# A change to a kernel

A Trainium2 kernel in Tile. Each change is traced through the code before it is run; then its result is given, and at the end why.

## The inputs

From the reference program:

~~~python
kernel_name = 'mk_gnn_preln_d1_gnn_r8_07dfc9'
def setup_inputs(seed: int=0):
    np.random.seed(seed)
    _w = jnp.asarray
    def _rec_inputs():
        import jax
        import jax.numpy as jnp
        _gk = jax.random.key(seed)
        x = -8.776e-05 + 1 * jax.random.normal(jax.random.fold_in(_gk, 1), (2500, 256), jnp.float32)
        src = jax.random.randint(jax.random.fold_in(_gk, 2), (80000,), 0, 2500, jnp.int32)
        dst = jax.random.randint(jax.random.fold_in(_gk, 3), (80000,), 0, 2500, jnp.int32)
        _o = jnp.argsort(dst, stable=True)
        src = src[_o]
        dst = dst[_o]
        return (x, src, dst)
    x, src, dst = _rec_inputs()
    def _L0_gnn_setup():
        import jax, jax.numpy as jnp
        import numpy as np
        N = 2500
        E = 40000
        DIN = 256
        DOUT = 256
        L = 3
        def _edge_conv(x, src, dst, W, b):
            xi = x[dst]
            xj = x[src]
            m = jnp.concatenate([xi, xj - xi], axis=-1) @ W + b
            s = jax.ops.segment_sum(m, dst, num_segments=N)
            cnt = jax.ops.segment_sum(jnp.ones((dst.shape[0],), m.dtype), dst, num_segments=N)
            return s / jnp.maximum(cnt, 1.0)[:, None]
        key = jax.random.key(seed)
        ks = jax.random.split(key, 4 + 2 * L)
        x = jax.random.normal(ks[0], (N, DIN), dtype=jnp.float32)
        edge_index = jax.random.randint(ks[1], (2, E), 0, N, dtype=jnp.int64)
        scale = 0.05
        inp = {'x': x, 'edge_index': edge_index}
        din = DIN
        for l in range(L):
            inp[f'W{l}'] = jax.random.normal(ks[2 + l], (2 * din, DOUT), dtype=jnp.float32) * scale
            inp[f'b{l}'] = jnp.zeros((DOUT,), dtype=jnp.float32)
            din = DOUT
        cat_dim = DIN + L * DOUT
        inp['Wf'] = jax.random.normal(ks[2 + L], (cat_dim, DOUT), dtype=jnp.float32) * scale
        inp['bf'] = jnp.zeros((DOUT,), dtype=jnp.float32)
        return inp
    _L0_gnn_all = _L0_gnn_setup()
    _L0_gnn_in = {k: v for k, v in _L0_gnn_all.items() if k in ('W0', 'b0', 'W1', 'b1', 'W2', 'b2', 'Wf', 'bf')}
    del _L0_gnn_all
    return {'x': x, 'src': src, 'dst': dst, 'L0_gnn_W0': _L0_gnn_in['W0'], 'L0_gnn_b0': _L0_gnn_in['b0'], 'L0_gnn_W1': _L0_gnn_in['W1'], 'L0_gnn_b1': _L0_gnn_in['b1'], 'L0_gnn_W2': _L0_gnn_in['W2'], 'L0_gnn_b2': _L0_gnn_in['b2'], 'L0_gnn_Wf': _L0_gnn_in['Wf'], 'L0_gnn_bf': _L0_gnn_in['bf']}
~~~

## The kernel

This version passes the check below. Parts that the changes do not touch are left out, as marked.

~~~python
from contextlib import ExitStack
import concourse.bass as bass
import concourse.tile as tile
from concourse import mybir
from concourse.masks import make_identity
from concourse._compat import with_exitstack
F32 = mybir.dt.float32
I32 = mybir.dt.int32
AF = mybir.ActivationFunctionType
OP = mybir.AluOpType
PSUM = bass.MemoryType.PSUM
DRAM = bass.MemoryType.DRAM
@with_exitstack
def general(ctx: ExitStack, tc: tile.TileContext, x, src, dst, Ws, bs, Wf, bf, out):
    nc = tc.nc
    P = 128
    N, D = x.shape
    E = src.shape[0]
    NT = (N + P - 1) // P
    NP = NT * P
    LAST = N - (NT - 1) * P
    L = len(Ws)
    DC = D // P
    NCH = E // P
    J = 5
    NB = NCH // J
    EB = J * P
    G = 512
    NG = NP // G
    TG = G // P
    KL = 5
    CELLS = NP * NP
    BIG = 4096.0
    assert E == NCH * P and NCH == NB * J and NP % G == 0 and NT % KL == 0 and EB < BIG
    assert CELLS + EB < 2 ** 24
    const = ctx.enter_context(tc.tile_pool(name="const", bufs=1))
    dram = ctx.enter_context(tc.tile_pool(name="dram", bufs=1, space=DRAM))
    ps_big = ctx.enter_context(tc.tile_pool(name="ps_big", bufs=2, space=PSUM))
    ps_one = ctx.enter_context(tc.tile_pool(name="ps_one", bufs=1, space=PSUM))
    ps_mix = ctx.enter_context(tc.tile_pool(name="ps_mix", bufs=2, space=PSUM))
    work = ctx.enter_context(tc.tile_pool(name="work", bufs=2))
    at = dram.tile([CELLS + EB, 1], F32, name="at")
    build = ctx.enter_context(ExitStack())
    bpool = build.enter_context(tc.tile_pool(name="build", bufs=1))
    bwork = build.enter_context(tc.tile_pool(name="bwork", bufs=3))
    src_i = bpool.tile([P, NCH], I32, name="src_i")
    dst_i = bpool.tile([P, NCH], I32, name="dst_i")
    nc.sync.dma_start(src_i, src.rearrange("(p c) -> p c", p=P))
    nc.scalar.dma_start(dst_i, dst.rearrange("(p c) -> p c", p=P))
    ZW = 5120
    zeros = bpool.tile([P, ZW], F32, name="zeros")
# ... lines 52 to 56 left out
    ident = const.tile([P, P], F32, name="ident")
    make_identity(nc, ident)
    ones = const.tile([P, 1], F32, name="ones")
    nc.vector.memset(ones, 1.0)
    acc = const.tile([P, NT, D], F32, name="acc")
# ... lines 62 to 67 left out
    def row_of(v, name):
        t = const.tile([P, D], F32, name=name)
        nc.scalar.dma_start(t, bass.AP(tensor=v.tensor, offset=v.offset, ap=[[0, P], [1, D]]))
        return t
    wf_sb = const.tile([P, (L + 1) * DC, D], F32, name="wf_sb")
    nc.scalar.dma_start(wf_sb, Wf.rearrange("(c p) d -> p c d", p=P))
    bf_sb = row_of(bf, "bf_sb")
    w_sb, b_sb = [], []
    for l in range(L):
        w = const.tile([P, 2 * DC, D], F32, name=f"w{l}")
        nc.scalar.dma_start(w, Ws[l].rearrange("(c p) d -> p c d", p=P))
        w_sb.append(w)
        b_sb.append(row_of(bs[l], f"b{l}"))
    order = bpool.tile([P, EB], I32, name="order")
    nc.gpsimd.iota(order, pattern=[[1, EB]], base=0, channel_multiplier=-1)
    spare_i = bpool.tile([P, J], I32, name="spare_i")
    nc.gpsimd.iota(spare_i, pattern=[[P, J]], base=CELLS, channel_multiplier=1)
    spare = bpool.tile([P, J], F32, name="spare")
    nc.vector.tensor_copy(spare, spare_i)
    weight = bpool.tile([P, J, EB], F32, name="weight")
# ... lines 88 to 90 left out
    key = bpool.tile([P, NCH], F32, name="key")
    nc.vector.scalar_tensor_tensor(key, src_i, float(NP), dst_i, op0=OP.mult, op1=OP.add)
    past = bpool.tile([P, NB, J], F32, name="past")
# ... lines 94 to 97 left out
    def behind(d):
        for o in latest:
            tc.add_manual_dep(d.ins, o.ins.name,
                              mybir.DependencyInfo(mybir.DependencyClass.Sync, mybir.DependencyReason.DATA),
                              reason="the same cells")
    def count_block(b):
        row = ps_big.tile([P, 2, G], F32, name="big").rearrange("p a n -> p (a n)")
# ... lines 105 to 107 left out
        found = bwork.tile([P, J], F32, name="found")
        for j in range(J):
            c = b * J + j
            junk = bwork.tile([P, EB], F32, name="junk", bufs=1)
            nc.vector.scalar_tensor_tensor(junk, row[:, :EB], key[:, c:c + 1], weight[:, j, :],
                                           op0=OP.is_equal, op1=OP.mult, accum_out=found[:, j:j + 1])
        cell = bwork.tile([P, J], F32, name="cell")
        nc.vector.scalar_tensor_tensor(cell, found, BIG, past[:, b, :], op0=OP.is_lt, op1=OP.mult)
        cell_i = bwork.tile([P, J], I32, name="cell_i")
        nc.vector.tensor_add(cell_i, cell, spare)
        adds = []
        for j in range(J):
# ... lines 120 to 124 left out
            behind(d)
            adds.append(d)
        latest[:] = adds
    h = [const.tile([P, NT, D], F32, name=f"h{i}") for i in range(2)]
    hT = const.tile([P, DC, NP], F32, name="hT")
    def take(l, t):
        ht = h[l % 2][:, t, :]
        pt = ps_one.tile([P, DC, P], F32, name="pt")
# ... lines 133 to 135 left out
        pf = ps_one.tile([P, D], F32, name="pf")
# ... lines 137 to 140 left out
        if l == L:
            n = P if t < NT - 1 else LAST
            nc.scalar.dma_start(out[t * P:t * P + n, :], acc[:n, t, :])
    def normalize(t):
        stats = work.tile([P, 6], F32, name="stats")
        nc.vector.bn_stats(stats, acc[:, t, :])
        mv = work.tile([P, 2], F32, name="mv")
        nc.vector.bn_aggr(mv, stats)
        rs = work.tile([P, 1], F32, name="rs")
# ... lines 150 to 152 left out
        n = work.tile([P, D], F32, name="n")
# ... lines 154 to 156 left out
    wd = [const.tile([P, DC, D], F32, name=f"wd{l}") for l in range(L)]
# ... lines 158 to 167 left out
    stream = ctx.enter_context(tc.tile_pool(name="stream", bufs=4))
    some = const.tile([P, NT], F32, name="some")
    share = const.tile([P, NT], F32, name="share")
    def group(l, g):
        hl, hn = h[l % 2], h[(l + 1) % 2]
        pa = ps_big.tile([P, 2, G], F32, name="big")
        if l == 0:
            total = work.tile([P, G], F32, name="total")
        for q in range(0, NT, KL):
            a = stream.tile([P, KL, G], F32, name="a")
            behind(nc.sync.dma_start(a, counts[:, q:q + KL, g * G:(g + 1) * G]))
            for k in range(q, q + KL):
# ... lines 180 to 182 left out
                if l == 0:
                    if k == 0:
                        nc.vector.tensor_copy(total, a[:, 0, :])
                    else:
                        nc.vector.tensor_add(total, total, a[:, k - q, :])
        agg = work.tile([P, DC, G], F32, name="agg")
        nc.vector.tensor_copy(agg[:, 0, :], pa[:, 0, :])
        nc.scalar.copy(agg[:, 1, :], pa[:, 1, :])
        if l == 0:
            pc = ps_one.tile([P, D], F32, name="pf")
# ... lines 193 to 198 left out
        for s in range(TG):
            t = g * TG + s
            pm = ps_mix.tile([P, 2, D], F32, name="pm")
# ... lines 202 to 207 left out
            m = work.tile([P, D], F32, name="m")
# ... lines 209 to 217 left out
class InOrder:
    def __init__(self, tc, engine):
        self.tc, self.engine = tc, engine
    def __getattr__(self, name):
        call = getattr(self.engine, name)
        def ordered(*args, **kwargs):
            return self.tc.keep_in_program_order(call(*args, **kwargs))
        return ordered
DONE = object()
def run(it):
    for _ in it:
        pass
def weave(one, n_one, two, n_two):
    i = j = 0
    while one is not None or two is not None:
        if two is None or (one is not None and i * n_two <= j * n_one):
            if next(one, DONE) is DONE:
                one = None
            i += 1
        else:
            if next(two, DONE) is DONE:
                two = None
            j += 1
def chain(*its):
    for it in its:
        yield from it
@with_exitstack
def by_windows(ctx: ExitStack, tc: tile.TileContext, x, src, dst, Ws, bs, Wf, bf, out, missing):
    nc = tc.nc
    PE, DVE, ACT, POOL, SP = nc.tensor, nc.vector, nc.scalar, nc.gpsimd, nc.sync
    PEo, DVEo, POOLo, ACTo, SPo = (InOrder(tc, e) for e in (PE, DVE, POOL, ACT, SP))
    P = 128
    N, D = x.shape
    E = src.shape[0]
    NT = (N + P - 1) // P
    NP = NT * P
    LAST = N - (NT - 1) * P
    L = len(Ws)
    DC = D // P
    R = E // P
    W = 6
    CH = 2
    S = 8
    CAP = CH * P
    SKIP = 2
    FEW = 112
    EDGES = 56
    SUMS = 8
    PAIRS = 4
    NW = (N - FEW) // W
    NV = NW * W
    WG = (NW + P - 1) // P
    IN_LAST = NW - (WG - 1) * P
    NONE = NP - 1
    NB = NT * W
    N1 = NT * (W - SKIP)
    BW = 4
    TURN = 3
    REP = 2
    AHEAD = 4
    GWS = []
    while sum(GWS) < NW:
        GWS.append(min(80, NW - sum(GWS)))
    G = max(GWS) * W
    GS = 480
    NG = len(GWS)
    Q = NT // 2
    BY_TURNS = [k for b in range(0, NT, 5) for i in (0, 1) for k in range(b + i, b + 5, 2)]
    assert NT == 2 * Q
    PAD = 96
    assert W <= S - 2 and NT * S <= 256
    MORE = 4 - R % 4
    HR = (R + MORE) // 2
# ... lines 291 to 293 left out
    const = ctx.enter_context(tc.tile_pool(name="const", bufs=1))
    dram = ctx.enter_context(tc.tile_pool(name="wdram", bufs=1, space=DRAM))
    wpool = ctx.enter_context(tc.tile_pool(name="wpool", bufs=2))
    first_layer = ctx.enter_context(ExitStack())
    early = first_layer.enter_context(tc.tile_pool(name="early", bufs=1))
    hot = first_layer.enter_context(tc.tile_pool(name="hot", bufs=2))
    head = [ctx.enter_context(ExitStack()) for _ in range(2)]
    ps_z = head[0].enter_context(tc.tile_pool(name="ps_z", bufs=4, space=PSUM, side="right"))
    ps_t = head[1].enter_context(tc.tile_pool(name="ps_t", bufs=2, space=PSUM))
    ps = [head[1].enter_context(tc.tile_pool(name="ps_c", bufs=2, space=PSUM))]
    def bank():
        return ps[-1].tile([P, 512], F32, name="bank")
    acc = const.tile([P, NT, D], F32, name="acc")
    hT = const.tile([P, DC, NP], F32, name="hT")
    zh = const.tile([P, 2, Q * D + 32], F32R, name="zh")
    zl = const.tile([P, 2, Q * D + 32], F32R, name="zl")
    key_m = early.tile([P, NW, CH, REP], BF16, name="key_m")
    key_n = early.tile([P, NW, CH, REP], BF16, name="key_n")
    away = early.tile([P, WG, CAP], BF16, name="away")
    cnt = early.tile([P, NP], BF16, name="cnt")
    share = const.tile([P, NT], F32, name="share")
    brow = const.tile([P, 2, D], F32, name="brow")
    bf_sb = const.tile([P, D], F32, name="bf_sb")
    ones = const.tile([P, 1], F32, name="ones")
    ones_b = const.tile([1, 1], BF16, name="ones_b")
    ident_b = const.tile([P, P], BF16, name="ident_b")
    iota_m = const.tile([P, P], BF16, name="iota_m")
    iota_n = const.tile([P, NB], BF16, name="iota_n")
    deg = const.tile([P, WG, W], F32, name="deg")
    gsum = const.tile([P, WG, W + 2], F32, name="gsum")
    nc_ = const.tile([P, W + 2], F32, name="nc_")
    deg_b = const.tile([P, WG, W], BF16, name="deg_b")
    lim = const.tile([P, WG], F32, name="lim")
    below = const.tile([P, WG], F32, name="below")
    const.tile([P, 16], F32, name="between")
    z_dram = [dram.tile([NP, D], F32, name=f"z_dram{l}") for l in range(L)]
    who = const.tile([P, EDGES], I32, name="who")
    sums0 = const.tile([P, SUMS, D], F32, name="sums0")
    sums = const.tile([P, 2, D], F32, name="sums")
    only = const.tile([P, FEW], F32, name="only")
    cnt_few = const.tile([P, FEW], F32R, name="cnt_few")
    mine = const.tile([P, W], F32, name="mine")
    most = const.tile([P, 1], F32, name="most")
# ... lines 337 to 339 left out
    b_dram = [dram.tile([P, Q, 3, GS], BF16, name=f"b_dram{i}") for i in range(len(pairs))]
    r_dram = [dram.tile([P, Q, GS], F32, name=f"r_dram{i}") for i in range(len(pairs))]
    a_dram = dram.tile([P, NT, GS], BF16, name="a_dram")
    apools = [first_layer.enter_context(tc.tile_pool(name="apool0", bufs=1))]
    pre = ctx.enter_context(ExitStack())
    pp = pre.enter_context(tc.tile_pool(name="pre", bufs=1))
    pw = pre.enter_context(tc.tile_pool(name="prework", bufs=2))
    shift = pp.tile([P, P + 1], F32, name="shift")
    ident = shift[:, :P]
    def tile_of(z, t):
        return z[:, t % 2, t // 2 * D:(t // 2 + 1) * D]
    def pair_of(z, q):
        return z[:, :, q * D:(q + 1) * D]
    dst_rows = dst.rearrange("(p c) -> p c", p=P)
    dst_i = pp.tile([P, R], I32, name="dst_i")
# ... lines 355 to 357 left out
    def load_x(queue, a, b):
        queue.dma_start(acc[:, a:min(b, NT - 1), :], xr[:, a:min(b, NT - 1), :])
        if b == NT:
            queue.dma_start(acc[:LAST, NT - 1, :], x[(NT - 1) * P:N, :])
# ... lines 362 to 367 left out
    def load_wb(l, queue=SP):
        ws[l] = wpool.tile([P, DC, D], F32, name="wt"), wpool.tile([P, DC, D], F32, name="wb", bufs=1)
        queue.dma_start(ws[l][1], Ws[l][D:2 * D, :].rearrange("(c p) d -> p c d", p=P))
    def load_wt(l, queue=SP):
        queue.dma_start(ws[l][0], Ws[l][0:D, :].rearrange("(c p) d -> p c d", p=P))
    def load_wf(l, queue=SP):
        wfs[l] = wpool.tile([P, DC, D], F32, name="wf", bufs=1)
        queue.dma_start(wfs[l], Wf[l * D:(l + 1) * D, :].rearrange("(c p) d -> p c d", p=P))
# ... lines 376 to 379 left out
    lim_i = pp.tile([P, WG], I32, name="lim_i")
# ... lines 381 to 383 left out
    limr_i = pp.tile([P, WG * P], I32, name="limr_i")
    POOLo.iota(limr_i[:, :NW], pattern=[[W, NW]], base=FEW, channel_multiplier=0)
    POOLo.iota(limr_i[:, NW:], pattern=[[1, WG * P - NW]], base=0, channel_multiplier=0)
    row_i = pp.tile([P, MORE], I32, name="row_i")
    POOLo.iota(row_i, pattern=[[0, MORE]], base=-P, channel_multiplier=1)
    make_identity(nc, ident)
    im_i = pp.tile([P, NT * S], I32, name="im_i")
# ... lines 391 to 393 left out
    nc_i = pp.tile([P, W + 2], I32, name="nc_i")
    POOL.iota(nc_i, pattern=[[-1, W + 2]], base=0, channel_multiplier=0)
    def load_b(l, queue=SP):
        queue.dma_start(brow[PAD:PAD + 1, l % 2, :], bs[l].rearrange("(o d) -> o d", o=1))
# ... lines 398 to 411 left out
    warm = pp.tile([P, 1], F32, name="warm")
    ACTo.activation(warm, ones, AF.Sqrt)
    idle = pp.tile([P, 512], BF16, name="idle")
    DVE.memset(idle, 0.0)
    cold = [0]
    def keep_warm(n):
        cold[0] = n
    def warmed(to):
        for _ in range(cold[0]):
            PEo.matmul(to, idle[:, :P], idle, start=True, stop=True)
        cold[0] = 0
        return to
    limr = pp.tile([P, WG * P], F32, name="limr")
    first = pp.tile([P, 1], F32, name="first")
    after = pp.tile([P, 1], F32, name="after")
    behind = pp.tile([P, WG * P], F32, name="behind")
    pick = pp.tile([P, WG * P], F32R, name="pick")
    dst_r = pp.tile([P, R + MORE], F32R, name="dst_r")
    base = pp.tile([P, 2, WG], F32, name="base")
    unlim = pp.tile([P, WG], F32, name="unlim")
    start_f = pp.tile([P, WG], F32, name="start_f")
    start_i = pp.tile([P, WG], I32, name="start_i")
# ... lines 434 to 436 left out
    longer = [dram.tile([E + CAP, 1], I32, name=f"longer{i}") for i in range(2)]
    rest = pp.tile([1, 2, CAP], I32, name="rest")
    def lengthen():
        for i, of in enumerate((src, dst)):
            DVEo.memset(rest[:, i, :], -i)
            SPo.dma_start(longer[i][0:E, :].rearrange("(p c) o -> p (c o)", p=16),
                          of.rearrange("(p c) -> p c", p=16))
            SPo.dma_start(longer[i][E:, :].rearrange("(p c) o -> p (c o)", p=1), rest[:, i, :])
    def small_numbers():
        DVEo.tensor_copy(iota_m, im_i[:, :P])
        DVEo.tensor_copy(iota_n.rearrange("p (c t) -> p t c", c=W), im_i.rearrange("p (t c) -> p t c", c=S)[:, :, 1:W + 1])
        DVEo.tensor_copy(nc_, nc_i)
    def limits():
        DVEo.tensor_copy(lim, lim_i)
        DVEo.tensor_copy(limr, limr_i)
        DVEo.tensor_scalar(below, lim, -1.0, None, op0=OP.add)
        DVEo.tensor_scalar(unlim, lim, -1.0, 0.5, op0=OP.mult, op1=OP.add)
        DVEo.tensor_scalar(after, row_i[:, 0:1], -1.0, float(2 ** 20), op0=OP.is_ge, op1=OP.mult)
        DVEo.tensor_copy(dst_r[:, :MORE], row_i)
    def find_first():
        DVEo.tensor_copy(first, dst_i[:, 0:1])
        DVEo.memset(first[0:1], -1.0)
    ahead = []
    def find_next():
        ahead.append(warmed(bank()))
        PEo.matmul(ahead[0][:, 0:1], shift[:, 1:], first, start=True, stop=True)
    def find_rows():
        DVEo.tensor_add(after, ahead[0][:, 0:1], after)
        DVEo.tensor_scalar(behind, limr, after, None, op0=OP.is_gt)
        DVEo.scalar_tensor_tensor(pick, limr, first, behind, op0=OP.is_gt, op1=OP.subtract)
    row = pp.tile([P, WG], F32, name="row")
    picked = {}
    def pick_half(i, o):
        pr = picked[i, o] = warmed(bank())
        PEo.matmul(pr[:, :HR], pick[:, i * P:(i + 1) * P], dst_r[:, o * HR:(o + 1) * HR], start=True, stop=True)
    def count_half(i, o):
        pr = picked.pop((i, o))
        junk = pp.tile([P, HR], BF16, name="junk1")
        ACTo.activation(junk, pr[:, :HR], AF.Sign, bias=unlim[:, i:i + 1], accum_out=base[:, o, i:i + 1])
        if o == 0:
            ACTo.copy(row[:, i:i + 1], pr[:, 0:1])
    def search(i, j):
        sl = slice(i, j)
        DVEo.tensor_add(base[:, 0, sl], base[:, 0, sl], base[:, 1, sl])
        DVEo.tensor_scalar(start_f[:, sl], row[:, sl], float(R), float(HR + P * R - MORE), op0=OP.mult, op1=OP.add)
        DVEo.scalar_tensor_tensor(start_f[:, sl], base[:, 0, sl], -0.5, start_f[:, sl], op0=OP.mult, op1=OP.add)
        n = min(j, WG - 1)
        DVEo.tensor_scalar(start_i[:, i:n], start_f[:, i:n], 0.0, float(E - CAP), op0=OP.max, op1=OP.min)
        if j == WG:
            DVEo.tensor_scalar(start_i[:, n:], start_f[:, n:], 0.0, float(E), op0=OP.max, op1=OP.min)
    def get_edges(i):
        es = pp.tile([P, CAP], I32, name=f"es{i}")
        ed = pp.tile([P, CAP], I32, name=f"ed{i}")
        for t, of in ((ed, dst_e), (es, src_e)) if i < WG - 1 else ((ed, longer[1]), (es, longer[0])):
            POOLo.indirect_dma_start(
                out=t, out_offset=None, in_=of,
                in_offset=bass.IndirectOffsetOnAxis(ap=start_i[:, i:i + 1], axis=0))
        edges[i] = es, ed
    parts = {}
    def key_parts(i):
        es, ed = edges[i]
        lo_i = pw.tile([P, CAP], I32, name="lo_i")
        DVEo.tensor_scalar(lo_i, es, P - 1, None, op0=OP.bitwise_and)
        DVEo.tensor_scalar(away[:, i, :], ed, below[:, i:i + 1], 0.0, op0=OP.subtract, op1=OP.max)
        DVEo.scalar_tensor_tensor(away[:, i, P:], away[:, i, P:], float(SKIP + 1), away[:, i, P:],
                                  op0=OP.is_ge, op1=OP.mult)
        parts[i] = [lo_i]
    def few_edges():
        es, ed = edges[WG - 1]
        own = pp.tile([P, EDGES], I32, name="own")
        POOLo.tensor_scalar(who, es[:, :EDGES], -NONE, None, op0=OP.add)
        POOLo.tensor_scalar(own, away[:, WG - 1, :EDGES], 1.0, None, op0=OP.is_equal)
        POOLo.tensor_tensor(who, who, own, op=OP.mult)
        POOLo.tensor_scalar(who, who, NONE, None, op0=OP.add)
    def key_low(i):
        km = pw.tile([P, CAP], F32, name="km")
        ACTo.copy(km, parts[i][0])
        parts[i][0] = km
    def key_high(i):
        es = edges[i][0]
        hi_i = es if i < WG - 1 else pp.tile([P, CAP], I32, name="hi_i")
        DVEo.tensor_scalar(hi_i, es, ~(P - 1), 4, op0=OP.bitwise_and, op1=OP.logical_shift_right)
        kn = pw.tile([P, CAP], F32, name="kn")
        DVEo.scalar_tensor_tensor(kn, away[:, i, :], float(W + 1), hi_i, op0=OP.min, op1=OP.add)
        parts[i].append(kn)
    def key_turn(i):
        pt = bank()
        for q, k in enumerate(parts[i]):
            for j in range(CH):
                PEo.transpose(pt[:, q * CAP + j * P:q * CAP + (j + 1) * P], k[:, j * P:(j + 1) * P], ident)
        parts[i] = pt
    def key_copy(i, q):
        n = min(P, NW - i * P)
        to = (key_m, key_n)[q]
        ACTo.copy(to[:, i * P:i * P + n, :, :].rearrange("p n j r -> p j n r"),
                  parts[i][:, q * CAP:(q + 1) * CAP].rearrange("p (j n) -> p j n", j=CH)[:, :, :n]
                  .unsqueeze(3).to_broadcast([P, CH, n, REP]))
    def degrees(i):
        for q in range(W + 2):
            junk = hot.tile([P, CAP], BF16, name="junk2")
# ... lines 537 to 545 left out
        for w0 in range(0, min(P, NW - i * P), P // 2):
            n = min(P // 2, NW - i * P - w0)
            pc = bank()
            for c in range(W):
                PEo.matmul(pc[:, :n * W].rearrange("p (w c) -> p w c", c=W)[:, :, c],
# ... lines 551 to 554 left out
        if i == WG - 1:
            pc = bank()
            PEo.matmul(pc[:, :FEW], deg_b[:, i, 0:1].to_broadcast([P, P]), ident_b[:, IN_LAST:IN_LAST + FEW],
                       start=True, stop=True)
# ... lines 559 to 561 left out
    def shares():
        cnt_n = bank()
        for t in range(NT):
            PEo.matmul(cnt_n[:, t:t + 1], cnt[0:1, t * P:(t + 1) * P], ones_b, start=True, stop=True)
        found = hot.tile([P, 1], F32, name="found")
        last = deg[:, WG - 1, :]
        DVEo.scalar_tensor_tensor(last, last, most, mine, op0=OP.min, op1=OP.mult)
        DVEo.reduce_sum(found, deg.rearrange("p i c -> p (i c)"), axis=mybir.AxisListType.X)
        pf = bank()
        PEo.matmul(pf[0:1, 0:1], found, ones, start=True, stop=True)
        DVEo.tensor_scalar(missing, pf[0:1, 0:1], float(E), None, op0=OP.not_equal)
        yield
        some = hot.tile([P, NT], F32, name="some")
# ... lines 575 to 579 left out
    mv = pp.tile([P, NT, 2], F32, name="mv")
    rs = pp.tile([P, NT], F32, name="rs")
    off = pp.tile([P, NT], F32, name="off")
    def stats(q):
        t0, t1 = 2 * q, 2 * q + 2
        sts = {}
        for t in range(t0, t1 + 1):
            if t < t1:
                sts[t] = pw.tile([P, 6], F32, name="st", bufs=3)
                DVEo.bn_stats(sts[t], acc[:, t, :])
            if t > t0:
                DVEo.bn_aggr(mv[:, t - 1, :], sts[t - 1])
    def spread(q, p):
        DVEo.tensor_scalar(rs[:, 2 * q:2 * p], mv[:, 2 * q:2 * p, 1], 1e-5, None, op0=OP.add)
    def roots(q, p):
        ACTo.activation(rs[:, 2 * q:2 * p], rs[:, 2 * q:2 * p], AF.Sqrt)
    def scales(q, p):
        t0, t1 = 2 * q, 2 * p
        DVEo.reciprocal(rs[:, t0:t1], rs[:, t0:t1])
        DVEo.scalar_tensor_tensor(off[:, t0:t1], mv[:, t0:t1, 0], -1.0, rs[:, t0:t1], op0=OP.mult, op1=OP.mult)
    def normalize(q):
        for t in (2 * q, 2 * q + 1):
            h = acc[:, t, :]
            if q >= 2:
                POOLo.tensor_scalar(h, h, rs[:, t:t + 1], off[:, t:t + 1], op0=OP.mult, op1=OP.add)
            else:
                ACTo.activation(h, h, AF.Identity, bias=off[:, t:t + 1], scale=rs[:, t:t + 1])
    turned, pz = {}, {}
    def turn(q):
        pt = turned[q] = warmed(ps_t.tile([P, 512], F32, name="turned"))
        for i in range(2):
            for c in range(DC):
                PEo.transpose(pt[:, i * D + c * P:i * D + (c + 1) * P], acc[:, 2 * q + i, c * P:(c + 1) * P], ident)
    def take_turned(q):
        ACTo.activation(hT[:, :, 2 * q * P:(2 * q + 2) * P].rearrange("p c (i n) -> p i c n", i=2),
                        turned.pop(q).rearrange("p (i c n) -> p i c n", i=2, c=DC), AF.Relu)
    def product(q, w):
        to = pz[q, w is wfs[0]] = warmed(ps_z.tile([P, DC * D], F32, name="pz"))
        for i in range(2):
            t = 2 * q + i
            for c in range(DC):
                PEo.matmul(to[:, i * D:(i + 1) * D], hT[:, c, t * P:(t + 1) * P], w[:, c, :],
                           start=(c == 0), stop=(c == DC - 1))
    zf0 = pp.tile([P, D], F32, name="zf0")
    def with_b():
        DVEo.tensor_add(zf0, pz[Q - 1, False][:, D:], brow[:, 0, :])
    def split_high(q):
        t, p = 2 * q, pz[q, False]
        if q == Q - 1:
            ACTo.copy(tile_of(zh, t), p[:, :D])
            ACTo.copy(tile_of(zh, t + 1), zf0)
        else:
            ACTo.copy(pair_of(zh, q), p.rearrange("p (i d) -> p i d", i=2))
    def split_low(q):
        t, p = 2 * q, pz.pop((q, False))
        if q == Q - 1:
            DVEo.tensor_sub(tile_of(zl, t), p[:, :D], tile_of(zh, t).bitcast(F32))
            DVEo.tensor_sub(tile_of(zl, t + 1), zf0, tile_of(zh, t + 1).bitcast(F32))
        else:
            DVEo.tensor_sub(pair_of(zl, q), p.rearrange("p (i d) -> p i d", i=2), pair_of(zh, q).bitcast(F32))
    def first_final(q):
        ACTo.copy(acc[:, 2 * q:2 * q + 2, :], pz.pop((q, True)).rearrange("p (i d) -> p i d", i=2))
    def add_rest(a, b):
        DVEo.tensor_add(acc[:, a:b, :], acc[:, a:b, :], bf_sb.unsqueeze(1).to_broadcast([P, b - a, D]))
        full = min(b, NT - 1)
        POOLo.dma_start(acc[:, a:full, :], xr[:, a:full, :], accum_op=OP.add)
        if b == NT:
            POOLo.dma_start(acc[:LAST, NT - 1, :], x[(NT - 1) * P:N, :], accum_op=OP.add)
    def final(l, *ts):
        po = bank()
        for i, t in enumerate(ts):
            for c in range(DC):
                PEo.matmul(po[:, i * D:(i + 1) * D], hT[:, c, t * P:(t + 1) * P], wfs[l][:, c, :],
                           start=(c == 0), stop=(c == DC - 1))
        for i, t in enumerate(ts):
            DVEo.scalar_tensor_tensor(acc[:, t, :], po[:, i * D:(i + 1) * D], share[:, t:t + 1], acc[:, t, :],
                                      op0=OP.mult, op1=OP.add)
            if l == L:
                n = P if t < NT - 1 else LAST
                SPo.dma_start(out[t * P:t * P + n, :], acc[:n, t, :])
    def group_of(g):
        return FEW + sum(GWS[:g]) * W, GWS[g] * W
    def touched(g):
        c0, n = group_of(g)
        return [t for t in range(NT) if (t + 1) * P > c0 and t * P < c0 + n]
    def new_a(g):
        return apools[g % 2].tile([P, NT, GS], F32R, name="a")
    windows = [(g, s, min(BW, GWS[g] - s)) for g in range(NG) for s in range(0, GWS[g], BW)]
    ones_of = {}
    def compare(b):
        if b >= len(windows):
            return
        g, s, nb = windows[b]
        w0 = sum(GWS[:g]) + s
        one_m = hot.tile([P, BW * CH, P], BF16, name="one_m", bufs=AHEAD)
        one_n = hot.tile([P, BW, NB + N1], BF16, name="one_n", bufs=AHEAD)
# ... lines 676 to 685 left out
    def counts(b):
        _, s, nb = windows[b]
        one_m, one_n = ones_of.pop(b)
        pb = counted[b] = bank()
        for w in range(nb):
            PEo.matmul(pb[:, w * NB:(w + 1) * NB], one_m[:, w * CH, :], one_n[:, w, :NB], start=True, stop=False)
            PEo.matmul(pb[:, (w + 1) * NB - N1:(w + 1) * NB], one_m[:, w * CH + 1, :], one_n[:, w, NB:],
                       start=False, stop=True)
    def take_counts(b, a):
        _, s, nb = windows[b]
        ACTo.copy(
            a[:, :, s * W:(s + nb) * W].rearrange("p t (w c) -> p t w c", c=W),
            counted.pop(b)[:, :nb * NB].rearrange("p (w c t) -> p t w c", w=nb, c=W))
    def build(g, a):
        bs = [b for b in range(len(windows)) if windows[b][0] == g]
        for i in range(0, len(bs), TURN):
            for b in bs[i:i + TURN]:
                counts(b)
            for b in bs[i:i + TURN]:
                take_counts(b, a)
            for b in bs[i:i + TURN]:
                compare(b + AHEAD)
            yield
    def finish(g, a):
        c0, n = group_of(g)
        if n < GS:
            DVEo.memset(a[:, :, n:].bitcast(F32), 0.0)
        ACTo.copy(a[PAD:PAD + 1, NT - 1, :n], cnt[PAD:PAD + 1, c0:c0 + n])
        gathered(GATHERED[g])
        store_a(g, a)
        yield
# ... lines 717 to 735 left out
    def by_count(g):
        c0, n = group_of(g) if g < NG else (0, FEW)
        for o in range(DC):
            DVEo.tensor_mul(hT[:, o, c0:c0 + n], hT[:, o, c0:c0 + n], cnt[:, c0:c0 + n])
    def keep_nodes(l, a, b):
        to = z_dram[l][a * P:b * P, :].rearrange("(q i p) d -> p i q d", i=2, p=P)
        ways = [(slice(0, 2), 0)] if b - a == 2 else [(i, slice(None)) for i in range(2)]
        def tiles_of(z):
            return z[:, :, a // 2 * D:b // 2 * D].bitcast(F32).rearrange("p i (q d) -> p i q d", d=D)
        for i, q in ways:
            SPo.dma_start(to[:, i, q, :], tiles_of(zh)[:, i, q, :])
        yield
        for i, q in ways:
            POOLo.dma_start(to[:, i, q, :], tiles_of(zl)[:, i, q, :], accum_op=OP.add)
    def gather(l):
        for e in range(EDGES):
            POOLo.indirect_dma_start(
                out=sums0[:, e % SUMS, :], out_offset=None, in_=z_dram[l][:, :],
                in_offset=bass.IndirectOffsetOnAxis(ap=who[:, e:e + 1], axis=0),
                **({"compute_op": OP.add} if e >= SUMS else {}))
            yield
    first_gather = [None, 0]
    def gathered(n):
        if first_gather[0] is None:
            first_gather[0] = gather(0)
        while first_gather[1] < n:
            next(first_gather[0], None)
            first_gather[1] += 1
    def add_sums(sums, n):
        while n > 1:
            n //= 2
            DVEo.tensor_add(sums[:, :n, :], sums[:, :n, :], sums[:, n:2 * n, :])
    taken = [0]
    def room():
        taken[0] += 2
        i = taken[0] % SUMS
        return sums0[:, i:i + 2, :]
    def gather_pairs(l):
        got = []
        for k in range(EDGES // 2 + PAIRS - 1):
# ... lines 776 to 779 left out
            if k < EDGES // 2:
                two = room()
                got.append(two)
                for i in range(2):
                    d = POOLo.indirect_dma_start(
                        out=two[:, i, :], out_offset=None, in_=z_dram[l][:, :],
                        in_offset=bass.IndirectOffsetOnAxis(ap=who[:, 2 * k + i:2 * k + i + 1], axis=0))
                    if k >= PAIRS and i == 0:
                        tc.add_manual_dep(d.ins, unit[0].ins.name, mybir.DependencyInfo(
# ... lines 789 to 792 left out
    def few_start(l):
        few_banks[:] = bank(), bank()
        for o, pa in enumerate(few_banks):
            for c in range(DC):
                PEo.matmul(pa[:, :FEW], ws[l][0][:, c, o * P:(o + 1) * P], hT[:, c, :FEW], start=(c == 0), stop=False)
            for z in (zh, zl):
                PEo.matmul(pa[:, :FEW], tile_of(z, NT - 1)[:, o * P:(o + 1) * P], cnt_few, start=False, stop=False)
    def few_end(sums):
        for o, pa in enumerate(few_banks):
            PEo.matmul(pa[:, :FEW], sums[:, 0, o * P:(o + 1) * P], only, start=False, stop=True)
            ACTo.activation(hT[:, o, :FEW], pa[:, :FEW], AF.Relu)
    unit = [None]
    def layer(l, g, a, own, PE=PE, ACT=ACT):
        c0, n = group_of(g)
        pa = ps_agg.tile([P, DC, 512], F32, name="pa")
# ... lines 808 to 812 left out
        for kind, i in units:
            last.update({o: (kind, i, o) for o in (range(DC) if kind == 0 else ways[i][:1])})
        for kind, i in units:
            if kind == 0:
                for o in range(DC):
                    for z in (zh, zl):
                        unit[0] = PE.matmul(pa[:, o, :n], tile_of(z, i)[:, o * P:(o + 1) * P], a[:, i, :n],
                                            start=(i == 0 and z is zh),
                                            stop=(z is zl and last[o] == (kind, i, o)))
            else:
                o, c = ways[i]
                unit[0] = PE.matmul(pa[:, o, :n], ws[l][0][:, c, o * P:(o + 1) * P], hT[:, c, c0:c0 + n],
                                    start=False, stop=(last[o] == (kind, i, o)))
            yield
        ACT.activation(hT[:, :, c0:c0 + n], pa[:, :, :n], AF.Relu)
    groups = [(0, 1), (1, 2), (2, 4), (4, 6), (6, 8), (8, Q)]
    a = new_a(0)
    kept = [keep_nodes(0, i, j) for i, j in ((0, 4), (10, 16), (16, NT), (4, 8), (8, 10))]
    acts = {
        "lim": limits, "first": find_first, "next": find_next, "pick": find_rows,
        "long": lengthen,
        "dstr": lambda: ACTo.copy(dst_r[:, MORE:], dst_i),
        "pk": lambda i: pick_half(i // 10, i % 10), "sg": lambda i: count_half(i // 10, i % 10),
        "se": lambda i: search(*((0, 1), (1, WG))[i]), "ge": get_edges,
        "ix": few_edges, "ka": key_parts, "km": key_low, "kb": key_high, "kt": key_turn,
        "k1": lambda i: key_copy(i, 0), "k2": lambda i: key_copy(i, 1),
        "io": small_numbers, "ws": lambda: DVEo.tensor_sub(ws[0][0], ws[0][0], ws[0][1]),
        "st": stats, "rs": lambda g: spread(*groups[g]), "sq": lambda g: roots(*groups[g]),
        "sc": lambda g: scales(*groups[g]), "N": normalize, "T": turn, "R": take_turned,
        "Z": lambda q: product(q, ws[0][1]), "V": lambda q: with_b(), "H": split_high, "L": split_low,
        "F": lambda q: product(q, wfs[0]), "G": first_final,
        "X": lambda i: next(kept[i]), "Y": lambda i: next(kept[i], None),
        "B": compare, "C": counts, "E": lambda b: take_counts(b, a),
        "warm": keep_warm,
    }
    order = """
        long warm8 lim io first next dstr st0 rs0 sq0 sc0 warm12 N0 pick pk00 sg00 pk01 sg01 st1 T0 pk11 R0 st4 rs1 sq1 pk30 se0
        sg11 sc1 Z0 pk20 N1 st5 sg30 ge0 T1 st6 R1 rs3 F0 sg20 pk21 sq3 st7 pk10 H0 F1 rs4 st3 sq4 sc4 G0 st9
        sc3 L0 sg21 N6 pk31 ka0 kb0 Z1 N5 st8 N7 G1 T6 rs5 sg10 sg31 km0 T5 se1 kt0 R6 H1 st2 F6 sq5 sc5 k10 k20
        rs2 Z6 ge1 L1 T7 B0 R5 R7 Z5 B1 C0 B2 ka1 G6 H6 N9 H5 C1 T9 F7 E0 ge2 kb1 R9 sq2 km1 E1 kt1 C2 B3 k21 Z9
        k11 N8 L6 B4 E2 L5 C3 B5 C4 T8 E3 E4 C5 V9 R8 E5 ge3 ka2 H9 sc2 Z7 H7 F8 G7 B6 N3 N2 ka3 km2 T2 R2 km3
        kb2 C6 T3 kb3 B7 L7 kt2 Z2 B8 B9 L9 X0 X1 E6 C7 k22 k12 kt3 H2 N4 ix Y0 Y1 E7 B10 k13 k23 Z8 L2 C8 T4 C9 E8
        C10 H8 X2 E9
        F9 B11 B12 C11 G8 E10 C12 R4 E12 E11 B13 F5 B14 C13 R3 B15 C14 E13 E14 L8 Y2 B16 Z3 G9 B17 C15 C16 H3 X3 E15
        G5 B18 F3 C17 E16 C18 F4 E17 B19 C19 Z4 L3 Y3 G3 B20 E18 B21 F2 E19 B22 H4 X4 L4 Y4 G4 B23 G2 ws
    """
    def perform(order):
        for name in order.split():
            act = name if name in acts else name[:2] if name[:2] in ("k1", "k2") else name.rstrip("0123456789")
            acts[act](*([int(name[len(act):])] if name != act else []))
    perform(order)
    head[1].close()
    banks0 = ctx.enter_context(ExitStack())
    ps_agg = banks0.enter_context(tc.tile_pool(name="ps_agg", bufs=2, space=PSUM))
    head[0].close()
    ps.append(banks0.enter_context(tc.tile_pool(name="ps", bufs=4, space=PSUM)))
    pre.close()
    apools.append(first_layer.enter_context(tc.tile_pool(name="apool1", bufs=1)))
    def later_loads():
        load_wb(1, SPo)
        load_wt(1, SPo)
        load_wf(1, SPo)
        SPo.dma_start(bf_sb, bass.AP(tensor=bf.tensor, offset=bf.offset, ap=[[0, P], [1, D]]))
        yield
    LATE = [NT] * 4
    GATHERED = [0, 10, 22, 34, 46]
    extra = chain(degrees(0), finish(0, a), later_loads(), degrees(1))
    for g in range(NG):
        at = {}
        own = LATE
        if g + 1 < NG:
            a1 = new_a(g + 1)
            one = build(g + 1, a1)
            left = -(-len([b for b in windows if b[0] == g + 1]) // TURN)
            units = NT + DC * DC
            at = {(i + 1) * (units - 1) // left - 1 for i in range(left)}
            if g:
                own = [u + 1 - i for i, u in enumerate(sorted(at)[1:5])]
        else:
            extra = shares()
        for u, _ in enumerate(layer(0, g, a, own, PEo, ACTo)):
            if u in at:
                next(one)
            next(extra, None)
            if g == 0 and u % 2:
                next(extra, None)
            if g == 0 and u == NT // 2 + 3:
                by_count(0)
            if u == NT - 1 and g + 1 < NG:
                run(extra)
                by_count(g + 1)
                if g == NG - 2:
                    by_count(NG)
        run(extra)
        if g + 1 < NG:
            run(finish(g + 1, a1))
            a = a1
        extra = chain(degrees(g + 2) if g + 2 < WG else ())
    gathered(EDGES)
    banks0.close()
    first_layer.close()
    ps.append(ctx.enter_context(tc.tile_pool(name="ps8", bufs=8, space=PSUM)))
    tmps = ctx.enter_context(tc.tile_pool(name="tmps", bufs=5))
    stage = ctx.enter_context(tc.tile_pool(name="stage", bufs=3))
    ready = ctx.enter_context(tc.tile_pool(name="ready", bufs=6))
    late = ctx.enter_context(tc.tile_pool(name="late", bufs=1))
    sh = late.tile([P, 2, Q * D + 32], F32R, name="sh")
    sl = late.tile([P, 2, Q * D + 32], F32R, name="sl")
    wsum = late.tile([P, 4, P], F32, name="wsum")
    S3, S5, S2, S4 = range(4)
    SEVEN = (("x", 0, 0), "b11"), (("x", 0, 1), "b21"), (("s", S4), "b22"), (("s", S5), "r1"), \
        (("s", S2), "r2"), (("s", S3), "r3"), (("x", 1, 1), "r4")
    CHUNKS = [(1, 2), (3, 4), (5, 6), (7, 8), (9, 0)]
    LEAD = 5
    def tmp():
        return tmps.tile([P, 512], F32, name="tmp")
    def combine(to, x):
        DVEo.tensor_sub(to[:, S3:S5 + 1, :], x[:, 0::3, :], x[:, 1:2, :].to_broadcast([P, 2, P]))
        DVEo.scalar_tensor_tensor(to[:, S2, :], to[:, S5, :], -1.0, x[:, 0, :], op0=OP.mult, op1=OP.subtract)
        DVEo.scalar_tensor_tensor(to[:, S4, :], x[:, 2, :], -1.0, to[:, S2, :], op0=OP.mult, op1=OP.subtract)
    def both_of(z, t):
        return z[:, t % 2, :Q * D].rearrange("p (i q d) -> p i q d", i=2, d=D)[:, :, t // 2, :]
    def sums_of(z, t):
        return z[:, t % 2, t // 2 * 2 * D:(t // 2 + 1) * 2 * D]
    def nodes_pair(l, t):
        two = t, t + Q
        pz = bank()
        for i, u in enumerate(two):
            for c in range(DC):
                PEo.matmul(pz[:, i * D:(i + 1) * D], hT[:, c, u * P:(u + 1) * P], ws[l][1][:, c, :],
                           start=(c == 0), stop=(c == DC - 1))
        zf = tmp()
        for i, u in enumerate(two):
            part = slice(i * D, (i + 1) * D)
            if u == NT - 1:
                DVEo.scalar_tensor_tensor(zf[:, part], pz[:, part], share[:, u:u + 1], brow[:, l % 2, :],
                                          op0=OP.mult, op1=OP.add)
            else:
                ACTo.activation(zf[:, part], pz[:, part], AF.Copy, scale=share[:, u:u + 1])
        SPo.dma_start(z_dram[l].rearrange("(h t p) d -> p h t d", h=2, p=P)[:, :, t, :],
                      zf.rearrange("p (h d) -> p h d", h=2))
        ACTo.copy(both_of(zh, t), zf.rearrange("p (h d) -> p h d", h=2))
        raw = tmp()
        combine(raw.rearrange("p (s n) -> p s n", s=4), zf.rearrange("p (s n) -> p s n", s=4))
        ACTo.copy(sums_of(sh, t), raw)
        DVEo.tensor_sub(both_of(zl, t), zf.rearrange("p (h d) -> p h d", h=2), both_of(zh, t).bitcast(F32))
        if l <= L:
            final(l, *two)
        DVEo.tensor_sub(sums_of(sl, t), raw, sums_of(sh, t).bitcast(F32))
    def part_of(what, z, j):
        if what[0] == "x":
            return tile_of((zh, zl)[z], j + what[2] * Q)[:, what[1] * P:(what[1] + 1) * P]
        return sums_of((sh, sl)[z], j)[:, what[1] * P:(what[1] + 1) * P]
    class Pair:
        def __init__(self, l, i):
            self.l, self.i = l, i
            self.one, self.two = (slice(c0, c0 + n) for c0, n in map(group_of, pairs[i]))
            self.bank = {}
        def load(self, c):
            st = stage.tile([P, 2, 3, GS], BF16, name="staged")
            r1 = stage.tile([P, 2, GS], F32R, name="r1")
            j0, j1 = CHUNKS[c]
            for k, n in ((0, 2),) if j1 == j0 + 1 else ((0, 1), (1, 1)):
                j = CHUNKS[c][k]
                SPo.dma_start(st[:, k:k + n, :, :], b_dram[self.i][:, j:j + n, :, :])
                SPo.dma_start(r1[:, k:k + n, :].bitcast(F32), r_dram[self.i][:, j:j + n, :])
            return st, r1
        def make(self, c, what, loaded, made):
            st, r1 = loaded
            if what == "r1":
                made[what] = r1
                return
            to = made[what] = ready.tile([P, 2, GS], F32R, name="block")
            if what[0] == "b":
                ACTo.copy(to, st[:, :, ("b11", "b21", "b22").index(what), :])
            else:
                r = {"r2": r1, "r3": made.get("r2"), "r4": made.get("r2")}[what].bitcast(F32)
                at = {"r2": 2, "r3": 0, "r4": 1}[what]
                if what == "r3":
                    DVEo.tensor_sub(to, r, st[:, :, at, :])
                else:
                    DVEo.tensor_add(to, r, st[:, :, at, :])
        def own_sums(self):
            one, two = self.one, self.two
            r = self.r = {k: tmp()[:, :GS] for k in ("r1", "r2", "r3", "r4")}
            DVEo.tensor_add(r["r1"], hT[:, 0, one], hT[:, 0, two])
            DVEo.tensor_add(r["r2"], r["r1"], hT[:, 1, two])
            DVEo.tensor_sub(r["r3"], r["r2"], hT[:, 0, one])
            DVEo.tensor_add(r["r4"], r["r2"], hT[:, 1, one])
        def multiply(self, c, part, what, made):
            if c == 0:
                self.bank[what] = bank()[:, :GS]
            to = self.bank[what]
            if c == len(CHUNKS) - 1:
                if part[0] == "x":
                    w = ws[self.l][0][:, part[2], part[1] * P:(part[1] + 1) * P]
                else:
                    w = wsum[:, part[1], :]
                m = {"b11": hT[:, 0, self.one], "b21": hT[:, 1, self.one], "b22": hT[:, 1, self.two]}.get(what)
                PEo.matmul(to, w, self.r[what] if m is None else m, start=False, stop=False)
            for k, j in enumerate(CHUNKS[c]):
                for z in range(2):
# ... lines 1015 to 1017 left out
        def take(self, what):
            m, one, two = self.bank.pop(what), self.one, self.two
            if what == "b11":
                self.e1 = tmp()[:, :GS]
# ... lines 1022 to 1035 left out
            elif what == "r3":
                DVEo.tensor_add(self.v, m, self.v)
                DVEo.tensor_add(hT[:, 1, two], self.v, self.e5)
                ACTo.activation(hT[:, :, two], hT[:, :, two], AF.Relu, scale=-1.0)
            else:
                DVEo.tensor_add(hT[:, 1, one], m, self.v)
                ACTo.activation(hT[:, :, one], hT[:, :, one], AF.Relu)
    class Alone:
        def __init__(self, l):
            self.l = l
            self.c0, self.n = group_of(alone)
        def load(self, c):
            st = stage.tile([P, 2, 3, GS], BF16, name="staged")
            st = st.rearrange("p a b n -> p (a b) n")[:, :4, :]
            SPo.dma_start(st, a_dram[:, 4 * c:4 * c + 4, :])
            return st
        def make(self, c, i, st, made):
            made[i] = ready.tile([P, 2, GS], F32R, name="block")
            ACTo.copy(made[i], st[:, 2 * i:2 * i + 2, :])
        def multiply(self, c, i, made):
            n = self.n
            if c == 0 and i == 0:
                self.banks = [bank(), bank()]
            for k in range(2):
                t = 4 * c + 2 * i + k
                for o in range(DC):
                    for z in (zh, zl):
                        unit[0] = PEo.matmul(self.banks[o][:, :n], tile_of(z, t)[:, o * P:(o + 1) * P],
                                             made[i][:, k, :n], start=(t == 0 and z is zh), stop=False)
            if c == 4 and i == 1:
                for o in range(DC):
                    for cc in range(DC):
                        PEo.matmul(self.banks[o][:, :n], ws[self.l][0][:, cc, o * P:(o + 1) * P],
                                   hT[:, cc, self.c0:self.c0 + n], start=False, stop=(cc == DC - 1))
                for o in range(DC):
                    ACTo.activation(hT[:, o, self.c0:self.c0 + n], self.banks[o][:, :n], AF.Relu)
    def steps_of(l):
        steps, loads = [], []
        for i in range(len(pairs)):
            p = Pair(l, i)
            for c in range(len(CHUNKS)):
                loads.append((p, c))
                made = {}
                for part, what in SEVEN:
                    steps.append((len(loads) - 1, p, c, part, what, made, 1.0 if c < 4 else 2.0))
        q = Alone(l)
        for c in range(5):
            loads.append((q, c))
            made = {}
            for i in range(2):
                steps.append((len(loads) - 1, q, c, None, i, made, 2.0))
        return steps, loads
    class Stream:
        def __init__(self, l):
            self.l = l
            self.steps, self.loads = steps_of(l)
            self.loaded, self.n = [], 0
        def load(self, upto):
            while len(self.loaded) < min(upto, len(self.loads)):
                p, c = self.loads[len(self.loaded)]
                self.loaded.append(p.load(c))
        def make(self, upto):
            while self.n < min(upto, len(self.steps)):
                m, p, c, part, what, made, _ = self.steps[self.n]
                p.make(c, what, self.loaded[m], made)
                self.n += 1
                if self.n == len(self.steps) or self.steps[self.n][0] != m:
                    self.load(m + 4)
        def run(self, tick, between):
            for n, (m, p, c, part, what, made, took) in enumerate(self.steps):
                for then in between.get(n, ()):
                    then()
                self.make(n + LEAD + 1)
                if isinstance(p, Pair):
                    if c == 2 and what == "b11":
                        p.own_sums()
                    p.multiply(c, part, what, made)
                    if c == len(CHUNKS) - 1:
                        p.take(what)
                else:
                    p.multiply(c, what, made)
                tick(n, took, p)
    ORDER = [1, 2, 3, 4, 5, 6, 7, 8, 9]
    DVEo.tensor_sub(ws[1][0], ws[1][0], ws[1][1])
    for l in range(1, L):
        stream = Stream(l)
        stream.load(3)
        before = sums0 if l == 1 else sums
        few_start(l - 1)
        for i, t in enumerate(ORDER):
            nodes_pair(l, t)
            if i == 7:
                add_sums(before, SUMS if l == 1 else 2)
                combine(wsum, ws[l][0].rearrange("p c (o n) -> p (c o) n", o=2))
                stream.make(LEAD)
        few = gather_pairs(l)
        def first_nodes():
            nodes_pair(l, 0)
            next(few)
            load_wf(l + 1, SPo)
            if l + 1 < L:
                load_b(l + 1, SPo)
                load_wb(l + 1, SPo)
                load_wt(l + 1, SPo)
        gone = [-11.0, 0]
        def tick(n, took, p):
            gone[0] += took if n >= 5 else 0
            while gone[0] >= 3.1:
                gone[0] -= 3.1
                next(few, None)
            if l == 1 and isinstance(p, Alone):
                if gone[1] < NT and gone[1] // 5 * 2 < 10:
                    add_rest(gone[1], gone[1] + 5)
                    gone[1] += 5
        stream.run(tick, {2: [lambda: few_end(before)], 5: [first_nodes]})
        run(few)
        if l + 1 < L:
            DVEo.tensor_sub(ws[l + 1][0], ws[l + 1][0], ws[l + 1][1])
    ts = [*range(1, NT - 3), NT - 1, NT - 3, NT - 2]
    few_start(L - 1)
    for i, t in enumerate(ts):
        if i == 4:
            add_sums(sums, 2)
        if i == 6:
            few_end(sums)
        if i == 12:
            final(L, 0)
        final(L, t)
def gnn_kernel(tc: tile.TileContext, x, src, dst, Ws, bs, Wf, bf, out):
    nc = tc.nc
    with tc.tile_pool(name="flag", bufs=1) as flag:
        missing = flag.tile([1, 1], I32, name="missing")
        by_windows(tc, x, src, dst, Ws, bs, Wf, bf, out, missing)
        again = nc.values_load(missing, min_val=0, max_val=1)
        with tc.If(again > 0):
            general(tc, x, src, dst, Ws, bs, Wf, bf, out)
_LAYERS = 3
_INS = ["x", "src", "dst"] + [f"L0_gnn_{n}{l}" for l in range(_LAYERS) for n in "Wb"] + ["L0_gnn_Wf", "L0_gnn_bf"]
def kernel(**inputs):
    import numpy as _np
    import concourse.bacc as _bacc
    import concourse.tile as _tile
    from concourse import mybir as _mybir
    from concourse.bass_utils import run_bass_kernel_spmd as _run
    nc = _bacc.Bacc("TRN2", target_bir_lowering=False, num_devices=1)
    arrays, aps = {}, {}
    for name in _INS:
        a = _np.ascontiguousarray(inputs[name])
        arrays[f"in_{name}_dram"] = a
        aps[name] = nc.dram_tensor(f"in_{name}_dram", a.shape, _mybir.dt.from_np(a.dtype), kind="ExternalInput").ap()
    shape = tuple(inputs["x"].shape)
    out = nc.dram_tensor("out_0_dram", shape, _mybir.dt.float32, kind="ExternalOutput").ap()
    with _tile.TileContext(nc) as tc:
        gnn_kernel(tc, aps["x"], aps["src"], aps["dst"],
                   [aps[f"L0_gnn_W{l}"] for l in range(_LAYERS)], [aps[f"L0_gnn_b{l}"] for l in range(_LAYERS)],
                   aps["L0_gnn_Wf"], aps["L0_gnn_bf"], out)
    r = _run(nc, [arrays], core_ids=[0])
    return r.results[0]["out_0_dram"]
~~~

## The check

Each version is built for the chip and then run in the instruction-level simulator with its race detector on. The run must end, and the outputs must be finite and agree with the reference within bounds. A version can fail by a data race, a semaphore race, a deadlock, NaN or inf, wrong values, a read of memory that it has not written, or a refusal by the build. The simulator fills memory that was never written with NaN and refuses most reads of bytes that still belong to an earlier tile. Tile gives a tile its slot at its first write; tiles of one tag take their slots in the order in which the code first writes them, while other ready work may be reordered; a deadlock over slots is found when the kernel is built.

## Change 1, to the kernel above

~~~diff
--- before.py
+++ after.py
@@ -911,7 +911,13 @@
     gathered(EDGES)
     banks0.close()
     first_layer.close()
-    ps.append(ctx.enter_context(tc.tile_pool(name="ps8", bufs=8, space=PSUM)))
+    sides = [ctx.enter_context(tc.tile_pool(name=f"ps_{side}", bufs=4, space=PSUM, side=side))
+             for side in ("left", "right")]
+    asked = [0]
+    def bank():
+        i = asked[0]
+        asked[0] += 1
+        return sides[1 if i < 4 else i % 2].tile([P, 512], F32, name="bank")
     tmps = ctx.enter_context(tc.tile_pool(name="tmps", bufs=5))
     stage = ctx.enter_context(tc.tile_pool(name="stage", bufs=3))
     ready = ctx.enter_context(tc.tile_pool(name="ready", bufs=6))
@@ -1139,7 +1145,7 @@
                 load_wt(l + 1, SPo)
         gone = [-11.0, 0]
         def tick(n, took, p):
-            gone[0] += took if n >= 5 else 0
+            gone[0] += took if n >= 8 else 0
             while gone[0] >= 3.1:
                 gone[0] -= 3.1
                 next(few, None)
@@ -1147,7 +1153,7 @@
                 if gone[1] < NT and gone[1] // 5 * 2 < 10:
                     add_rest(gone[1], gone[1] + 5)
                     gone[1] += 5
-        stream.run(tick, {2: [lambda: few_end(before)], 5: [first_nodes]})
+        stream.run(tick, {2: [lambda: few_end(before)], 8: [first_nodes]})
         run(few)
         if l + 1 < L:
             DVEo.tensor_sub(ws[l + 1][0], ws[l + 1][0], ws[l + 1][1])
~~~

### Trace

1. Hunks.
- Hunk 1: the pool `ps8` (8 slots, tag `bank`) becomes `ps_left` and `ps_right`, 4 slots each. A new `bank()` sends request i to right for i<4, then even i to left and odd i to right.
- Hunk 2: `tick` counts from n>=8 instead of 5, which paces `next(few, None)`.
- Hunk 3: `first_nodes` moves from step 5 to step 8 of `stream.run`.

2. Space. `banks0.close()` precedes the new pools and both `head` stacks are closed. 4+4 tiles of [128,512] fp32 take 8 banks of 2 KiB, the whole PSUM, which fits. `bank` is rebound in the scope of `by_windows`, so `final` and `few_start` use the new version.

3. Hunk 3 against `CHUNKS = [(1, 2), (3, 4), (5, 6), (7, 8), (9, 0)]`. `nodes_pair(l, 0)` writes tile 0 and tile Q of zh/zl, and sums 0 of sh/sl. With 7 steps per chunk, j=0 is first read in chunk 4, steps 28-34, after step 8. `own_sums` runs at c==2, step 14. `few_end` at step 2 writes `hT[:, o, :FEW]` before `nodes_pair(l, 0)` reads `hT[:, c, 0:128]`. The data order holds.

4. Hunk 2. The first `next(few, None)` from tick needs gone >= 3.1 from -11, so it comes well after the `next(few)` inside `first_nodes`. `run(few)` drains the rest. The gathers still follow the `z_dram` write of tile 0.

5. Numbering the requests for l=1.
- `few_start(0)`: i=0,1, both right, live until `few_end` at step 2.
- `nodes_pair(1,1)`: pz i=2 right, `final` po i=3 right.
- t=2: pz i=4 left, po i=5 right, and so on to t=9: pz i=18 left, po i=19 right.
Right holds two few banks plus rotating po tiles. Each po is released by the DVE reads in `final`, which depend on nothing later. Nothing blocks here.

6. Stream, pair 0, c==0: `self.bank[what] = bank()[:, :GS]`.
- n=0 b11: i=20 L. n=1 b21: i=21 R.
- n=2: `few_end` reads i=0,1 and allocates nothing; b22: i=22 L.
- r1: i=23 R. r2: 24 L. r3: 25 R. r4: 26 L.
Left now holds 4 tiles (20, 22, 24, 26) and right holds 3 (21, 23, 25). All seven stay live until `p.take(what)` at `c == len(CHUNKS) - 1`, steps 28-34.

7. Step 8, `first_nodes` then `nodes_pair(1, 0)`: `pz = bank()` is i=27, odd, right, which takes the fourth right slot. Then `final(l, *two)` calls `po = bank()`, i=28, even, left. Left is full. Does any left tile release before po is needed? b11 (i=20) is released by `take("b11")` at step 28, after the chunk 4 matmuls on that bank. The freed pz slot is in the right pool and cannot serve a left tile.

8. Is there a cycle? The po matmuls in `final` are issued through `PEo.matmul`, wrapped by `keep_in_program_order`. The later `multiply` matmul `PEo.matmul(to, w, self.r[what] if m is None else m, ...)` at c==4 is also ordered, writes bank b11, and stands after po in program order. So po's first write needs a left slot, the slot needs b11's release, the release needs that c==4 matmul to have run, and the matmul is kept behind po's matmuls. The same holds for b22, r2 and r4, each with its own c==4 `PEo.matmul`. The cycle closes on printed lines.
A second path exists on DVE: `DVEo.tensor_sub(sums_of(sl, t), raw, ...)` follows the `DVEo.scalar_tensor_tensor` that reads po, and chunk 4 reads `sums_of(sl, 0)` for r2.

9. The inner matmul of `multiply` and parts of `take` and `gather_pairs` are left out; the count above uses printed `bank()` calls only. A parity check: had the seven banks started on an odd i, right would hold 4 and left 3. Then pz would land on the next i, even, left, and po on odd, right, which is full. Both parities block, so an offset in the count does not change the finding.

10. The single pool against this case. With 8 shared slots and 7 live, pz takes the spare slot. Its readers (`ACTo.activation` into zf, the DVE op for u==NT-1) run before `final`, so pz releases and po reuses that slot. The split into two pools removes that reuse, since consecutive requests alternate sides.

11. Weighing. Space, data order and gather order close. The slot cycle at i=28 is independent of timing and is met in the first layer of the stream. A deadlock over slots is found at build time, before any simulation, so the forecast is a deadlock.

Verdict before the run: it deadlocks (chance of passing: 5 in 100).

### Result

The version deadlocked.

~~~text
DeadlockException: Deadlock detected!
Tile bank_3395 (needed by I-3396, InstMatmult from kernel.py::224) is waiting for a slot of tag 'bank' (without tag= or offset=, a tile's tag is its name) of pool 'ps_left' (bufs=4); all of that tag's slots are held by bank_3320, bank_3342, bank_3356, bank_3368.
Tile wf_3427 (needed by I-3428, InstDMACopy from kernel.py::224) is waiting for a slot of tag 'wf' (without tag= or offset=, a tile's tag is its name) of pool 'wpool' (bufs=1); all of that tag's slots are held by wf_1266.
If the tiles on a line above must be live at the same time, raise bufs= for their tag or give some of them another tag.
[cut]
~~~

## Trying a fix

Steps 7 and 8 found it: `bank_3395` is `po` of `first_nodes`, and `bank_3320`, `bank_3342`, `bank_3356`, `bank_3368` are b11, b22, r2, r4, all in `ps_left`. `wf_3427` waits behind that `final`, which reads `wf_1266`. Both requests need the right side's spare slot; the message is cut.

~~~diff
--- before.py
+++ after.py
@@ -915,7 +915,10 @@
              for side in ("left", "right")]
     asked = [0]
+    fixed = [None]
     def bank():
         i = asked[0]
         asked[0] += 1
+        if fixed[0] is not None:
+            return sides[fixed[0]].tile([P, 512], F32, name="bank")
         return sides[1 if i < 4 else i % 2].tile([P, 512], F32, name="bank")
     tmps = ctx.enter_context(tc.tile_pool(name="tmps", bufs=5))
@@ -1137,5 +1140,7 @@
         few = gather_pairs(l)
         def first_nodes():
+            fixed[0] = asked[0] % 2
             nodes_pair(l, 0)
+            fixed[0] = None
             next(few)
             load_wf(l + 1, SPo)
~~~

Requests 27 and 28 now both go right, where three accumulators leave one slot. The `ACTo.activation` reads into `zf` release `pz` before `po` needs it, and they wait on nothing after step 8. The count still advances, so with likely two pairs the second layer starts its seven at 58 and fixes 65 and 66 right too. No PSUM is added. Left-out lines of `take`, or a race from the later gathers, remain the risk. Chance of passing: 86 in 100.

The patched version passed the check.

The run bears out that one side's spare slot serves both `pz` and `po` in each stream layer, the right side's in the first; the patched version was not run on a chip. The patch cures the fault and keeps both pools and step 8. It gives up alternation for that one pair, so `po` waits for the reads of `pz`. The pair count behind 58, 65 and 66 was a guess at left-out lines. The later start of `tick` was not tested alone.

## Why change 1 failed

The rule comes from the printed code and the deadlock message: a slot is free only after its tile's last access, and a slot of one pool cannot serve a tile of another. An allocation that must finish before any of its pool's holders can end therefore needs a free slot in that pool. Before the change, `first_nodes` came at step 5, when five accumulators were live, and one pool of 8 left three slots, any of which could serve `pz` or `po`.

On a chip. The build stops while the instructions are being ordered, so no program exists and nothing reaches a chip.

The trace in hindsight. One detail is false: step 10 counts the DVE op for `u == NT - 1` among the readers of `pz`, but `nodes_pair(l, 0)` covers u = 0 and u = 10, so only the two `ACTo.activation` calls read that `pz`. The finding does not depend on it.

Steps 6 to 8 decided it, and they hold on the count and the ordered matmuls. The second path through `sums_of(sl, 0)` in step 8 rests partly on left-out lines of `multiply`, and the printed part of the message does not name it. Step 10 describes a single pool with step 8, which was not run. The patched version keeps the split and step 8, so neither is a fault by itself: the side chosen for `po` while four left tiles are live is.

To carry over. When a pool is split, or an allocating call is moved, number the requests and count the live tiles per pool at each call affected. Where a pool is full, check whether every holder's last access must come after the use of the tile that waits, by program order or by data.
